# A change to a kernel

A Trainium2 kernel in raw Bass. Each change is traced through the code before it is run; then its result is given, and at the end why.

## The inputs

From the reference program:

~~~python
kernel_name = 'mk_adj_resnorm_d4_adj_r2_64a9f6'
~~~

The reference program's inputs, by name, type and shape:

~~~text
x: float32 [64, 128, 128]
adj: int32 [64, 128, 128]
nodemask: float32 [64, 128]
L0_gnn_W_fwd: float32 [128, 128]
L0_gnn_W_bwd: float32 [128, 128]
L0_gnn_W_loop: float32 [128, 128]
L0_gnn_Wg_fwd: float32 [128, 128]
L0_gnn_Wg_bwd: float32 [128, 128]
L0_gnn_Wg_loop: float32 [128, 128]
L0_gnn_b_fwd: float32 [39, 128]
L0_gnn_b_bwd: float32 [39, 128]
L0_gnn_b_loop: float32 [1, 128]
L0_gnn_bg_fwd: float32 [39, 128]
L0_gnn_bg_bwd: float32 [39, 128]
L0_gnn_bg_loop: float32 [1, 128]
L1_gnn_W: float32 [128, 128]
L1_gnn_a_1: float32 [128, 1]
L1_gnn_a_2: float32 [128, 1]
L1_gnn_a_12: float32 [128, 128]
L1_gnn_W_1: float32 [128, 128]
L1_gnn_W_2: float32 [128, 128]
L2_gnn_Wq: float32 [128, 128]
L2_gnn_bq: float32 [128]
L2_gnn_Wk: float32 [128, 128]
L2_gnn_bk: float32 [128]
L2_gnn_Wv: float32 [128, 128]
L2_gnn_bv: float32 [128]
L2_gnn_Wo: float32 [128, 128]
L2_gnn_bo: float32 [128]
L3_gnn_W: float32 [128, 128]
L3_gnn_a: float32 [32]
~~~

## The kernel

This version passes the check below. Parts that the changes do not touch are left out, as marked.

~~~python
from contextlib import ExitStack
import concourse.bass as bass
from concourse import mybir
F32 = mybir.dt.float32
BF16 = mybir.dt.bfloat16
I32 = mybir.dt.int32
ALU = mybir.AluOpType
ACT = mybir.ActivationFunctionType
AX = mybir.AxisListType
GRAPHS, N, D = 64, 128, 128
LAYERS = 4
G = 4
BATCHES = GRAPHS // G
W = G * D
HEADS = 8
HD = D // HEADS
HP = 32
HQ = 4
# ... lines 19 to 23 left out
def need(eng, sem, value):
    if not isinstance(value, int) or value > 0:
        eng.wait_ge(sem, value)
def need_or(eng, sem, value, before, count):
    if isinstance(value, int) and value <= 0:
# ... lines 29 to 35 stand in the diff
    return not isinstance(b, int) or 0 <= b < BATCHES
def every_batch(eng, body, before=False, after=0):
    for b in range(-1 if before else 0, BATCHES + after):
        body(b, b % 2, b // 2)
def later_layers(layer1, layer2, layer3):
    for t in range(BATCHES + 1):
        layer1(t)
    for t in range(-4, 0):
        layer2(t)
    for t in range(3):
        layer1(BATCHES + 1 + t)
        layer2(t)
    two_layers(layer2, layer3)
# ... lines 49 to 56 stand in the diff
    with ctx:
        def sb(name, shape, dt=F32):
            return ctx.enter_context(nc.sbuf_tensor(name, shape, dt))
        sems = {}
        def sem(name):
            if name not in sems:
                sems[name] = ctx.enter_context(nc.semaphore(name))
            return sems[name]
# ... lines 65 to 67 left out
        bank = [pair[i // 2][:, i % 2 * 512:i % 2 * 512 + 512] for i in range(8)]
        def cols(i, n=D):
            return slice(i * n, i * n + n)
        identf = sb("identf", [128, 128])
        identb = sb("identb", [128, 128], BF16)
        center = sb("center", [128, 128])
        headmask = sb("headmask", [128, HEADS])
        sel1 = sb("sel1", [128, HEADS * 128], BF16)
        sel2 = sb("sel2", [128, HEADS * 128], BF16)
# ... lines 77 to 96 left out
        bo3 = sb("bo3", [128, W], BF16)
# ... lines 98 to 113 left out
        wh_w = sb("wh_w", [128, D + 2 * HEADS])
        X = sb("X", [128, GRAPHS * D])
        mask1 = sb("mask1", [128, GRAPHS * N], BF16)
        mask2 = sb("mask2", [128, GRAPHS * N], BF16)
# ... lines 118 to 123 left out
        xT = [sb(f"xT{s}", [128, W]) for s in range(2)]
        yb = [sb(f"yb{s}", [128, W]) for s in range(4)]
# ... lines 126 to 128 left out
        loopm = [sb(f"loopm{s}", [128, W]) for s in range(2)]
        hg = [sb(f"hg{s}", [128, 2 * W]) for s in range(2)]
        vals = [sb(f"vals{s}", [128, W]) for s in range(2)]
        work = [sb(f"work{s}", [128, 2 * W]) for s in range(2)]
        uT = [hg[s][:, 0:W] for s in range(2)]
        y2 = [hg[s][:, W:2 * W] for s in range(2)]
        small_t = vals
        lk = [work[s][:, 0:W] for s in range(2)]
        e1 = loopm
        pT1 = [work[s][:, W:2 * W] for s in range(2)]
        elu = [sb(f"elu{s}", [128, W]) for s in range(2)]
        xw1 = [sb(f"xw1{s}", [128, W]) for s in range(2)]
        z1 = [sb(f"z1{s}", [128, W]) for s in range(2)]
# ... lines 142 to 146 left out
        arena = sb("arena", [128, 16 * W])
        adj = arena[:].bitcast(I32)
        P2 = [arena[:, cols(i, 2 * W)] for i in range(3)]
        pT2 = [arena[:, cols(3 + i, 2 * W)] for i in range(2)]
        kk = [arena[:, cols(5 + i, 2 * W)] for i in range(2)]
        on = [arena[:, cols(14 + i, W)] for i in range(2)]
        onT = y2[0]
        t3 = kk
        vx = [sb(f"vx{s}", [128, G * HEADS * HP]) for s in range(2)]
        nmx2 = [sb(f"nmx2{i}", [128, HEADS]) for i in range(2)]
        rd3 = [sb(f"rd3{i}", [128, HEADS]) for i in range(2)]
        oT = [sb(f"oT{i}", [128, 2 * N]) for i in range(2)]
        eT = [sb(f"eT{s}", [128, W], BF16) for s in range(2)]
        ep = sb("ep", [128, G * 128], BF16)
        block = ctx.enter_context(nc.Block())
        def v3(ap, a):
            return ap.rearrange("p (a c) -> p a c", a=a)
        def x_of(b):
            return X[:, bass.ts(b, W)]
        def adj_of(b):
            return adj[:, bass.ts(b, W)]
# ... lines 168 to 186 stand in the diff
            return len(prep) - 1
        add(hg_w["loop"][:, 0:D], nat["L0_gnn_W_loop"])
        p = add(gT["loop"][:], nat["L0_gnn_Wg_loop"])
        add(hg_w["loop"][:, D:2 * D], nat["L0_gnn_W_loop"], gT["loop"][:], p)
        first = len(prep)
# ... lines 192 to 209 left out
        def prep_copies(eng, copy, steps):
            for i in steps:
                dst = prep[i][0]
                eng.wait_ge(sem("prep_mm"), i + 1)
                copy(dst, bank[4 + i % 4][:, 0:dst.shape[-1]]).then_inc(sem("prep"), 1)
# ... lines 215 to 225 left out
        ga = sb("ga", [128, N], I32)[:]
# ... lines 227 to 234 left out
        def if_general(eng, body):
            eng.wait_ge(sem("flag_set"), 1)
            value = eng.value_load(flag[0:1, 0:1], min_val=0, max_val=1)
            with eng.If(value > 0):
                eng.wait_ge(sem("L0_norm_done"), BATCHES)
                body(eng)
                eng.wait_ge(sem("G_again"), 16 * BATCHES)
# ... lines 242 to 250 left out
        def general_sync(sp):
            def body(sp):
                def bias(r):
                    sp.wait_ge(sem("G_hg"), GRAPHS * (r + 1))
# ... lines 255 to 271 left out
                sp.wait_ge(sem("G_kept"), 16 * GRAPHS)
                for b in range(BATCHES):
                    sp.dma_start(v3(adj_of(b), G), t["adj"][bass.ts(b, G)].rearrange("g n m -> n g m")).then_inc(sem("G_again"), 16)
# ... lines 275 to 280 left out
        def general_dve(dve):
            def body(dve):
# ... lines 283 to 285 left out
                def bias(r):
                    dve.wait_ge(sem("G_onehot"), GRAPHS * (r + 1))
                    dve.wait_ge(sem("G_bias"), 64 * (r + 1))
                    nc.vector.tensor_scalar(rel[:], rel[:], 1.0, None, ALU.add).then_inc(sem("G_rel"), 1)
                def step(i, g, loop, r):
# ... lines 291 to 297 left out
                    nc.vector.tensor_scalar(onehot[:, N:2 * N], gaf, rel[:], None, ALU.is_equal).then_inc(sem("G_onehot"), 1)
# ... lines 299 to 332 left out
        def l3_weights(dve):
# ... lines 334 to 342 left out
            for part in range(3):
                at = slice(32 * part, 32 * part + 1)
                dve.wait_ge(sem("bo_set"), 2 + 2 * part)
                nc.vector.tensor_copy(bo_part[:], bo2[:]).then_inc(sem("bo_set"), 1)
                dve.wait_ge(sem("bo_set"), 3 + 2 * part)
                nc.vector.tensor_copy(v3(bo3[at, :], G), bo_part[at, :].unsqueeze(1).broadcast_to([1, G, D]))
                nc.vector.tensor_tensor(bo2[:], bo2[:], bo_part[:], ALU.subtract).then_inc(sem("bo_set"), 1)
# ... lines 350 to 355 left out
            nc.vector.tensor_reduce(a3_sum[:], v3(a3_prod[:], 2 * HEADS), AX.X, ALU.add).then_inc(sem("dve_set"), 1)
# ... lines 357 to 367 left out
        def general_pe(pe):
            pe.wait_ge(sem("top_set"), 1)
            nc.tensor.transpose(bank[7][0:1, 0:128], topmost[:], identf[:]).then_inc(sem("top_mm"), 1)
            def body(pe):
                def step(i, g, loop, r):
                    mm = nc.tensor.matmul
# ... lines 374 to 378 left out
                    if loop:
                        mm(bank[2][:, 0:2 * D], gxT, hg_w["loop"][:], start=True, stop=True).then_inc(sem("G_hg_mm"), 1)
                    else:
                        mm(bank[2][:, 0:2 * D], gxT, hg_w["fwd"][:], start=True, stop=True)
                        mm(bank[2][:, 2 * D:4 * D], gxT, hg_w["bwd"][:], start=True, stop=True).then_inc(sem("G_hg_mm"), 1)
                    pe.wait_ge(sem("G_vals"), i + 1)
                    if loop:
                        mm(bank[3][:, 0:D], onehot[:, N:2 * N], gvals[:, 0:D], start=True, stop=True).then_inc(sem("G_z_mm"), 1)
                    else:
                        mm(bank[3][:, 0:D], onehot[:, 0:N], gvals[:, 0:D], start=True, stop=False)
                        mm(bank[3][:, 0:D], onehot[:, N:2 * N], gvals[:, D:2 * D], start=False, stop=True).then_inc(sem("G_z_mm"), 1)
                general_steps(pe, step)
            if_general(pe, body)
        def general_pool(pool):
            def body(pool):
                def norm(g):
# ... lines 395 to 398 left out
                    nc.gpsimd.tensor_scalar(xg[:], yb[0][:, 0:D], gln[:, 0:1], gln[:, 2:3], ALU.add, ALU.mult)\
                      .then_inc(sem("G_norm"), 1)
                norm(0)
                with pool.Fori(1, GRAPHS) as g:
# ... lines 403 to 405 left out
        def _(sp):
            for b in range(BATCHES):
                sp.dma_start(v3(x_of(b), G), t["x"][bass.ts(b, G)].rearrange("g n d -> n g d"))\
                  .then_inc(sem(f"x_loaded{b}"), 16)
                sp.dma_start(v3(adj_of(b), G), t["adj"][bass.ts(b, G)].rearrange("g n m -> n g m"))\
                  .then_inc(sem(f"adj_loaded{b}"), 16)
            general_sync(sp)
            for b in range(BATCHES):
                sp.wait_ge(sem("L3_norm_done"), b + 1)
                sp.dma_start(out[bass.ts(b, G)].rearrange("g n d -> n g d"), v3(x_of(b), G)).then_inc(sem("stored"), 16)
            sp.wait_ge(sem("stored"), 16 * BATCHES)
        def norm_pow(pool, L, b, s, turn):
            pool.wait_ge(sem(f"L{L}_stats_done"), b + 1)
            nc.gpsimd.tensor_tensor(ln[s][:, 2 * G:3 * G], ln[s][:, G:2 * G], neghalf[:], ALU.pow)
            pool.drain()
        def norm_scale(L, b, s, graphs):
            for g in graphs:
                last = nc.gpsimd.tensor_scalar(x_of(b)[:, cols(g)], y_of(L, b)[:, cols(g)], ln[s][:, g:g + 1],
                                               ln[s][:, 2 * G + g:2 * G + g + 1], ALU.add, ALU.mult)
            if g == G - 1:
                last.then_inc(sem(f"L{L}_norm_done"), 1)
        def norm_pool(pool, L, b, s, turn):
            norm_pow(pool, L, b, s, turn)
# ... lines 429 to 436 stand in the diff
                    dve.wait_ge(sem(f"L{L - 1}_norm_done"), BATCHES - 1 + b)
            else:
                dve.wait_ge(sem(f"L{L}_norm_done"), b - 1)
        def stats_nodes(dve, L, b, s, graphs):
            dve.wait_ge(sem(f"L{L}_y_done"), b + 1)
            for g in graphs:
                nc.vector.bn_stats(bn[s][:, cols(g, 6)], y_of(L, b)[:, cols(g)])
        def stats_done(dve, L, s):
# ... lines 445 to 448 left out
            m = v3(mv[s][:], G)
            nc.vector.tensor_scalar(ln[s][:, 0:G], m[:, :, 0], -1.0, None, ALU.mult)
            nc.vector.tensor_scalar(ln[s][:, G:2 * G], m[:, :, 1], EPS, None, ALU.add)\
              .then_inc(sem(f"L{L}_stats_done"), 1)
        def stats_dve(dve, L, b, s):
            stats_nodes(dve, L, b, s, range(G))
            stats_done(dve, L, s)
        @block.gpsimd
        def _(pool):
# ... lines 458 to 461 left out
            nc.gpsimd.memset(sel1[:], 0.0)
            nc.gpsimd.memset(sel2[:], 0.0)
# ... lines 464 to 474 left out
            nc.gpsimd.tensor_copy(identb[:], identf[:]).then_inc(sem("ident"), 1)
            select(headmask[:], [[-HD, HEADS]], 0, ALU.is_ge, 0.0)
            select(headmask[:], [[HD, HEADS]], HD - 1, ALU.is_ge, 0.0, -1)
            for part in range(3):
                select(sel2[:].rearrange("p (h c) -> p h c", h=HEADS), [[-1, HEADS], [0, 128]], -32 * part)
                select(sel1[:].rearrange("p (h c) -> p h c", h=HEADS), [[-1, HEADS], [0, 128]], -32 * part - HEADS)
# ... lines 481 to 483 left out
            nc.gpsimd.memset(ep[:], 0.0).then_inc(sem("pool_ready"), 1)
            every_batch(pool, lambda b, s, turn: norm_pool(pool, 0, b, s, turn))
            general_pool(pool)
            def layer1(t):
# ... lines 488 to 491 left out
                if real(b):
                    p = v3(lk[b % 2], G)
                    pool.wait_ge(sem("L1_max"), b + 1)
                    nc.gpsimd.tensor_tensor(p, p, nm1[b % 2][:].unsqueeze(2).broadcast_to([128, G, N]), ALU.add)\
                      .then_inc(sem("L1_less_max"), 1)
                b = t - 3
                if real(b):
                    pool.wait_ge(sem("L1_elu"), b + 1)
                    nc.gpsimd.tensor_tensor(yb[b % 2][:], elu[b % 2][:], x_of(b), ALU.add)\
# ... lines 501 to 504 left out
            def layer2(t):
                if graph(t):
                    pool.wait_ge(sem("L2_max"), t + 1)
                    nc.gpsimd.tensor_tensor(v3(P2[t % 3], HEADS), v3(P2[t % 3], HEADS),
                                            nmx2[t % 2][:].unsqueeze(2).broadcast_to([128, HEADS, N]), ALU.add)\
                      .then_inc(sem("L2_less_max"), 1)
                b, j = t // G - 3, t % G
                if j == 3 and real(b):
                    norm_pow(pool, 2, b, b % 2, b // 2)
                    norm_scale(2, b, b % 2, (0, 1))
                if j == 0 and real(b - 1):
                    norm_scale(2, b - 1, (b - 1) % 2, (2, 3))
# ... lines 517 to 523 stand in the diff
                b, j = t // G, t % G
                if j == 0 and real(b - 2):
                    pool.wait_ge(sem("L3_on"), G * (b - 1))
                    y = y_of(3, b - 2)
                    nc.gpsimd.tensor_tensor(y[:], y[:], x_of(b - 2), ALU.add).then_inc(sem("L3_y_done"), 1)
# ... lines 529 to 533 left out
            later_layers(layer1, layer2, layer3)
        @block.scalar
        def _(act):
# ... lines 537 to 544 left out
            loads += [(a_cols[:, 0:1], col(t["L1_gnn_a_1"])), (a_cols[:, 1:2], col(t["L1_gnn_a_2"])),
# ... lines 546 to 548 left out
                      (a3_row[:], row(t["L3_gnn_a"], 2 * HD))]
            sems["n_params"] = 16 * len(loads)
            act.wait_ge(sem("pool_set"), 1)
            def layer0(b, s, turn):
                if real(b + 1):
                    act.wait_ge(sem("L0_xT_mm"), b + 2)
                    need(act, sem("L0_hg_mm"), b)
                    nc.scalar.copy(xT[1 - s][:], bank[0]).then_inc(sem("L0_xT"), 1)
# ... lines 557 to 573 left out
            nc.scalar.mul(qk_bias[:, 2:3], qk_bias[:, 0:1], HD ** -0.5).then_inc(sem("bq_scaled"), 1)
            prep_copies(act, nc.scalar.copy, range(first, len(prep)))
            general_act(act)
            def layer1(t):
# ... lines 578 to 598 left out
                if real(t):
# ... lines 600 to 603 left out
                    nc.scalar.copy(xT[t % 2][0:D - 1, :], bank[0][0:D - 1, :]).then_inc(sem("L1_xT"), 1)
                b = t - 2
                if real(b):
                    act.wait_ge(sem("L1_pT_mm"), b + 1)
                    need(act, sem("L1_z_mm"), b - 1)
                    nc.scalar.copy(pT1[b % 2], bank[4]).then_inc(sem("L1_pT"), 1)
# ... lines 610 to 614 left out
                if real(b):
# ... lines 616 to 619 left out
                    for i in range(2):
                        nc.scalar.copy(v3(y2x[s][:], G)[:, 2 * i:2 * i + 2, 0:D], v3(bank[3 + 2 * i], 2)[:, :, cols(1)])
                    for i in range(2):
                        last = nc.scalar.activation(v3(xw1[s][:, cols(i, 2 * D)], 2), v3(bank[3 + 2 * i], 2)[:, :, cols(0)],
                                                    ACT.Identity, bias=minus_one[:])
                    last.then_inc(sem("L1_xw"), 1)
            def layer2(t):
                b, j = t // G, t % G
                if j == 1 and real(b + 1):
# ... lines 629 to 634 stand in the diff
                    nc.scalar.copy(vx[b % 2][:].rearrange("p (a c) -> p a c", c=HP)[:, :, 0:HD],
                                   v3(bank[7], G * HEADS)).then_inc(sem("L2_v"), 1)
                if j == 2 and real(b + 1):
                    act.wait_ge(sem("L2_k_mm"), b + 2)
                    need(act, sem("L2_s_mm"), G * b)
                    if b == -1:
                        act.wait_ge(sem("kmask_set"), 2)
                        act.wait_ge(sem("mask2_made"), BATCHES)
                    k = kk[(b + 1) % 2].rearrange("p (g e n) -> p e g n", g=G, e=2)
                    for e in range(2):
                        last = nc.scalar.activation(k[:, e], v3(first_k(b), G), ACT.Identity, bias=bk2[:, e:e + 1],
                                                    scale=evenodd[:, e:e + 1])
                    last.then_inc(sem("L2_k"), 1)
                if j == 3 and real(b + 1):
                    act.wait_ge(sem("L2_q_mm"), b + 2)
                    need(act, sem("L2_s_mm"), G * b)
                    nc.scalar.activation(qT[(b + 1) % 2], first_q(b), ACT.Identity, bias=qk_bias[:, 2:3],
                                         scale=HD ** -0.5).then_inc(sem("L2_q"), 1)
# ... lines 653 to 659 stand in the diff
                    nc.scalar.activation(p, p, ACT.Exp).then_inc(sem("L2_exp"), 1)
                if graph(t - 2):
                    act.wait_ge(sem("L2_pT_mm"), t - 1)
                    need(act, sem("L2_pv_mm"), t - 3)
                    nc.scalar.copy(pT2[t % 2], pair[2]).then_inc(sem("L2_pT"), 1)
            def layer3(t):
                g = t - 4
                if graph(g):
                    act.wait_ge(sem("L3_pT_mm"), g + 1)
# ... lines 669 to 683 stand in the diff
                    nc.scalar.mul(t3[t % 2], pair[t % 2], ALPHA).then_inc(sem("L3_scaled"), 1)
                if graph(g):
# ... lines 686 to 701 stand in the diff
                nc.vector.memset(vx[s][:], 0.0)
            nc.vector.memset(bias3[:], 0.0).then_inc(sem("dve_set"), 1)
            dve.wait_ge(sem("dve_set"), 1)
            for s in range(2):
                nc.vector.memset(vx[s][:].rearrange("p (a c) -> p a c", c=HP)[:, :, HD:HD + 1], 1.0)
            prep_copies(dve, nc.vector.tensor_copy, range(first))
            dve.wait_ge(sem("L0_params"), 64)
            rest = hg_bias
            for part in range(3):
                row = slice(32 * part, 32 * part + 1)
                nc.vector.tensor_copy(bias_part[:], rest[:]).then_inc(sem("bias_split"), 1)
                dve.wait_ge(sem("bias_split"), 2 * part + 1)
                for i in range(2):
                    nc.vector.tensor_copy(bias3[row, cols(i, 2 * D)], bias_part[row, :])
                nc.vector.tensor_tensor(bias_rest[:], rest[:], bias_part[:], ALU.subtract).then_inc(sem("bias_split"), 1)
                dve.wait_ge(sem("bias_split"), 2 * part + 2)
                rest = bias_rest
            def layer0(b, s, turn):
                if real(b):
# ... lines 721 to 723 left out
                    nc.vector.tensor_scalar(mask1[:, bass.ts(b, W)], adj_of(b), 0.0, MASKED, ALU.is_le, ALU.mult)
                    dve.wait_ge(sem("L0_gate"), b + 1)
                    for i in range(2):
                        last = nc.vector.tensor_tensor(v3(vals[s][:, cols(i, 2 * D)], 2), v3(bank[1 + 3 * s + i], 4)[:, 0:4:2, :],
                                                       v3(hg[s][:, cols(i, 2 * D)], 2), ALU.mult)
                    last.then_inc(sem("L0_vals"), 1)
                if real(b - 1):
                    dve.wait_ge(sem("L0_z_mm"), b)
                    y_slot_free(dve, 0, b - 1)
                    nc.vector.scalar_tensor_tensor(yb[1 - s][:], bank[3], 0.0, x_of(b - 1), ALU.max, ALU.add)\
# ... lines 734 to 736 left out
            for s in range(2):
                nc.vector.memset(v3(y2x[s][:], G)[:, :, D:D + 1], 1.0)
                nc.vector.memset(xT[s][96:128, :], 1.0).then_inc(sem("ones_row"), 1)
            dve.wait_ge(sem("L0_top"), BATCHES)
# ... lines 741 to 744 left out
            def layer1(t):
                if real(t):
                    nc.vector.tensor_scalar(mask2[:, bass.ts(t, W)], adj_of(t), 0.0, MASKED, ALU.is_equal, ALU.mult)\
# ... lines 748 to 752 left out
                if real(b):
# ... lines 754 to 758 left out
                    nc.vector.tensor_reduce(nm1[s][:], v3(lk[s], G), AX.X, ALU.max, negate=True).then_inc(sem("L1_max"), 1)
# ... lines 760 to 766 left out
                if real(b):
                    s = b % 2
                    dve.wait_ge(sem("L1_z_mm"), b + 1)
                    nc.vector.reciprocal(rd1[s][:].rearrange("p (i g) -> p i g", i=2), v3(pair[3], 2)[:, :, D:2 * D + 2:D + 1])\
# ... lines 771 to 776 left out
            def layer2(t):
                b, j = t // G, t % G
                if graph(t):
                    p = P2[t % 3].rearrange("p (s e n) -> p s e n", s=4, e=2)
                    s = quad[:].rearrange("p (s e n) -> p s e n", s=4, e=4)[:, :, 0:2]
                    dve.wait_ge(sem("L2_s_mm"), t + 1)
# ... lines 783 to 788 stand in the diff
                    dve.wait_ge(sem("L2_masked"), t + 1)
                    need(dve, sem("L2_less_max"), t - 1)
                    nc.vector.tensor_reduce(nmx2[t % 2][:], v3(P2[t % 3], HEADS), AX.X, ALU.max, negate=True)\
                      .then_inc(sem("L2_max"), 1)
                g = t - 4
                if graph(g):
                    o = bank[7][:, 0:2 * N].rearrange("p (h c) -> p h c", h=HEADS)
                    dve.wait_ge(sem("L2_out_mm"), g + 1)
                    nc.vector.reciprocal(rd3[g % 2][:], o[:, :, HD]).then_inc(sem("L2_rden"), 1)
                    if g % G == 0:
                        need(dve, sem("L2_onT_mm"), g // G - 1)
                    dve.wait_ge(sem("L2_rden"), g + 1)
                    nc.vector.tensor_tensor(v3(on[g // G % 2][:, cols(g % G)], HEADS), o[:, :, 0:HD],
                                            rd3[g % 2][:].unsqueeze(2).broadcast_to([128, HEADS, HD]), ALU.mult)\
                      .then_inc(sem("L2_on"), 1)
                if j < 2 and real(b - 3):
                    stats_nodes(dve, 2, b - 3, (b - 3) % 2, (2 * j, 2 * j + 1))
                last = b - 2 == BATCHES - 1
                if j == (0 if last else 2) and real(b - 2):
                    dve.wait_ge(sem("L2_onT_mm"), b - 1)
                    need(dve, sem("L2_o_mm"), b - 2)
                    nc.vector.tensor_copy(onT, out_bank(b - 2)).then_inc(sem("L2_onT"), 1)
                if j == (1 if last else 3) and real(b - 2):
                    dve.wait_ge(sem("L2_o_mm"), b - 1)
                    y_slot_free(dve, 2, b - 2)
                    nc.vector.tensor_tensor(yb[b % 2][:], out_bank(b - 2), x_of(b - 2), ALU.add).then_inc(sem("L2_y_done"), 1)
            def layer3(t):
                g = t - 5
                o = bank[7][:, 2 * N:4 * N].rearrange("p (h c) -> p h c", h=HEADS)
                if graph(g):
# ... lines 819 to 821 left out
                    nc.vector.reciprocal(rd3[g % 2][:], o[:, :, HD]).then_inc(sem("L3_rden"), 1)
                    dve.wait_ge(sem("L3_rden"), g + 1)
                    nc.vector.tensor_tensor(v3(y_of(3, g // G)[:, cols(g % G)], HEADS), o[:, :, 0:HD],
# ... lines 825 to 844 stand in the diff
                if j == 3 and real(b - 2):
                    stats_done(dve, 3, b % 2)
                if graph(t - 1):
                    dve.wait_ge(sem("L3_leaky"), t)
                    need(dve, sem("L3_less_max"), t - 2)
                    nc.vector.tensor_reduce(nmx2[(t - 1) % 2][:], v3(p, HEADS), AX.X, ALU.max, negate=True)\
# ... lines 851 to 853 left out
            later_layers(layer1, layer2, layer3)
        @block.tensor
        def _(pe):
            mm = nc.tensor.matmul
            pe.wait_ge(sem("ident"), 1)
            pe.wait_ge(sem("L0_params"), 64)
            prep_pe(pe, range(first))
            def transposes(dst, src, n):
                for i in range(n):
                    last = nc.tensor.transpose(dst[:, cols(i)], src[:, cols(i)], identf[:])
                return last
            def layer0(b, s, turn):
                if real(b):
# ... lines 867 to 870 left out
                    for i in range(2):
                        mm(bank[1 + 3 * s + i], ones[:], bias3[:], start=True, stop=False)
                        for g in range(2):
                            last = mm(bank[1 + 3 * s + i][:, cols(g, 2 * D)], xT[s][:, cols(2 * i + g)], hg_w["loop"][:],
                                      start=False, stop=g == 1)
                    last.then_inc(sem("L0_hg_mm"), 1)
                if real(b + 1):
                    pe.wait_ge(sem(f"x_loaded{b + 1}"), 16)
                    need(pe, sem("L0_xT"), b + 1)
                    transposes(bank[0], x_of(b + 1), G).then_inc(sem("L0_xT_mm"), 1)
# ... lines 881 to 889 left out
            prep_pe(pe, range(first, len(prep)))
            general_pe(pe)
            def layer1(t):
                b = t - 1
                if real(b):
# ... lines 895 to 897 left out
                    mm(bank[1], bil[:], xT[s][:], start=True, stop=True).then_inc(sem("L1_u_mm"), 1)
                    need(pe, sem("L1_leaky"), b)
                    mm(bank[2], identb[:], mask1[:, bass.ts(b, W)], start=True, stop=False)
                if real(t):
                    pe.wait_ge(sem("L0_norm_done"), t + 1)
                    need(pe, sem("L1_xT"), t)
                    transposes(bank[0], x_of(t), G).then_inc(sem("L1_xT_mm"), 1)
                if real(b):
                    pe.wait_ge(sem("L1_uT"), b + 1)
                    for g in range(G):
                        last = mm(bank[2][:, cols(g)], uT[s][:, cols(g)], xT[s][:, cols(g)], start=False, stop=g == G - 1)
# ... lines 909 to 915 left out
                if real(b):
                    need_or(pe, sem("L1_xw"), b, sem("L0_y_done"), BATCHES)
                    for g in range(G):
                        last = mm(bank[3 + 2 * (g // 2)][:, cols(g % 2, 2 * D)], xT[s][:, cols(g)], w12c[:], start=True, stop=True)
                    last.then_inc(sem("L1_xw_mm"), 1)
                b = t - 2
                if real(b):
                    pe.wait_ge(sem("L1_pT"), b + 1)
                    pe.wait_ge(sem("L1_xw"), b + 1)
                    need(pe, sem("L1_z"), b)
# ... lines 926 to 937 stand in the diff
                pe.wait_ge(sem("L2_onT"), b + 1)
                if b == 0:
                    pe.wait_ge(sem("bo_set"), 8)
                mm(out_bank(b), ones[:], bo3[:], start=True, stop=False)
                for g in range(G):
                    last = mm(out_bank(b)[:, cols(g)], onT[:, cols(g)], oT_w[:], start=False, stop=g == G - 1)
                last.then_inc(sem("L2_o_mm"), 1)
            def layer2(t):
                b, j = t // G, t % G
                s = b % 2
                if graph(t):
                    if j == 0:
                        pe.wait_ge(sem("L2_k"), b + 1)
                        pe.wait_ge(sem("L2_q"), b + 1)
                    need(pe, sem("L2_masked"), t)
                    for i in range(4):
# ... lines 954 to 959 stand in the diff
                        last = mm(bank[7][:, cols(g)], xT[s][:, cols(g)], vT_w[:], start=True, stop=True)
                    last.then_inc(sem("L2_v_mm"), 1)
                if j == 2 and real(b + 1):
                    pe.wait_ge(sem("L2_xT"), b + 2)
                    need(pe, sem("L2_v"), b + 1)
                    need(pe, sem("L2_on"), t - 4)
                    mm(first_k(b), kT_w[:], xT[1 - s][:], start=True, stop=True).then_inc(sem("L2_k_mm"), 1)
                if j == 3 and real(b - 2) and b - 2 < BATCHES - 2:
                    back(b - 2)
                if j == 3 and real(b + 1):
                    pe.wait_ge(sem("L2_k"), b + 2)
                    if b < 0:
# ... lines 972 to 977 stand in the diff
                    need(pe, sem("L2_oT"), g)
                    if j == 0:
# ... lines 980 to 991 stand in the diff
                if graph(t - 2):
                    pe.wait_ge(sem("L2_exp"), t - 1)
                    need(pe, sem("L2_pT"), t - 2)
                    for i in range(2):
                        last = transposes(bank[4 + i], P2[(t - 2) % 3][:, cols(i, W)], HQ)
                    last.then_inc(sem("L2_pT_mm"), 1)
                g = t - 4
                if graph(g):
                    pe.wait_ge(sem("L2_oT"), g + 1)
                    need(pe, sem("L2_on"), g)
                    if j == 1 and real(b):
                        pe.wait_ge(sem("L2_v"), b + 1)
                    if j == 2 and real(b + 1):
# ... lines 1005 to 1010 stand in the diff
                    if b == 0:
                        pe.wait_ge(sem("L1_z"), BATCHES)
# ... lines 1013 to 1018 stand in the diff
                    need(pe, sem("L2_oT"), min(t - 2, GRAPHS))
                    project_out(b - 2)
# ... lines 1021 to 1043 stand in the diff
                    need(pe, sem("L3_on"), g)
                    if g % G == 0:
                        pe.wait_ge(sem("L3_v"), g // G + 1)
                    for h in range(HEADS):
                        last = mm(bank[7][HP * (h % 4):HP * (h % 4) + HP, cols(h // 4)],
                                  vx[g // G % 2][:, cols(HEADS * (g % G) + h, HP)], pT2[g % 2][:, cols(h)],
                                  start=True, stop=True)
# ... lines 1051 to 1084 stand in the diff
            later_layers(layer1, layer2, layer3)
def kernel(**inputs):
    import numpy as np
    import concourse.bacc as bacc
# ... lines 1089 to 1095 left out
    out = nc.dram_tensor("out", (GRAPHS, N, D), F32, kind="ExternalOutput").ap()
# ... lines 1097 to 1099 left out
~~~

## The check

Each version is built for the chip and then run in the instruction-level simulator with its race detector on. The run must end, and the outputs must be finite and agree with the reference within bounds. A version can fail by a data race, a semaphore race, a deadlock, NaN or inf, wrong values, a read of memory that it has not written, or a refusal by the build. The simulator fills memory that was never written with NaN and refuses most reads of bytes that still belong to an earlier tile.

## Change 1, to the kernel above

~~~diff
--- before.py
+++ after.py
@@ -29,7 +29,8 @@
         eng.wait_ge(before, count)
     else:
         eng.wait_ge(sem, value)
-AHEAD, BEHIND = 5, 13
+AHEAD, BEHIND = 4, 13
+LAP = 6
 def graph(t):
     return 0 <= t < GRAPHS
 def real(b):
@@ -49,8 +50,8 @@
 def two_layers(layer2, layer3):
     for t in range(3, GRAPHS):
         layer2(t)
-    for t in range(-AHEAD, GRAPHS + BEHIND):
-        layer2(GRAPHS + AHEAD + t)
+    for t in range(GRAPHS + BEHIND):
+        layer2(GRAPHS + t)
         layer3(t)
 def build(nc, t, out):
     ctx = ExitStack()
@@ -168,19 +169,21 @@
         def heads_of(mask, b, g):
             return mask[:, bass.ts(G * b + g, N)].unsqueeze(1).broadcast_to([128, HQ, N])
         def y_of(L, b):
-            return yb[b % 4 if L == 3 else b % 2]
+            return yb[(b + 2) % 4 if L == 3 else b % 2]
         def z_of(g, n):
             return bank[6 + g // 2][:, g % 2 * (D + 1):g % 2 * (D + 1) + n]
         def first_k(b):
             return bank[1] if b < 0 else bank[7]
         def first_q(b):
             return bank[5] if b < 0 else bank[7]
-        def early(t):
-            return bank[3] if t < 0 else bank[6]
+        def rows_of(t):
+            return P2[(t + GRAPHS) % 3]
+        def pv_bank(g):
+            return bank[6] if g < GRAPHS - 1 else bank[4]
         def proj(t):
             return bank[0] if t < 0 else bank[6]
         def out_bank(b):
-            return bank[6] if b < BATCHES - 2 else bank[4]
+            return bank[5] if b == BATCHES - 2 else bank[6]
         prep = []
         def add(dst, lhsT, rhs=None, after=-1):
             prep.append((dst, lhsT, rhs, after))
@@ -429,8 +432,8 @@
             norm_scale(L, b, s, range(G))
         def y_slot_free(dve, L, b):
             if L == 3:
-                if b < 2:
-                    dve.wait_ge(sem("L2_norm_done"), BATCHES - 1 + b)
+                if b in (2, 3):
+                    dve.wait_ge(sem("L2_norm_done"), BATCHES - 3 + b)
                 need(dve, sem("L3_norm_done"), b - 3)
             elif b < 2:
                 if L > 0:
@@ -517,7 +520,7 @@
             def layer3(t):
                 if graph(t - 1):
                     pool.wait_ge(sem("L3_max"), t)
-                    p = P2[(t - 1) % 3]
+                    p = rows_of(t - 1)
                     nc.gpsimd.tensor_tensor(v3(p, HEADS), v3(p, HEADS),
                                             nmx2[(t - 1) % 2][:].unsqueeze(2).broadcast_to([128, HEADS, N]), ALU.add)\
                       .then_inc(sem("L3_less_max"), 1)
@@ -629,6 +632,18 @@
                     act.wait_ge(sem("L2_xT_mm"), b + 2)
                     need(act, sem("L2_v_mm"), b)
                     nc.scalar.copy(xT[(b + 1) % 2][:], proj(t - 1)).then_inc(sem("L2_xT"), 1)
+                if t in (GRAPHS - 3, GRAPHS + 1):
+                    first = t - GRAPHS + 3 >> 2
+                    act.wait_ge(sem("L3_xT_mm"), first + 1)
+                    nc.scalar.copy(xT[first][:], bank[6]).then_inc(sem("L3_xT"), 1)
+                if t == GRAPHS - 1:
+                    act.wait_ge(sem("L3_eT_mm"), 1)
+                    nc.scalar.copy(eT[0][:], bank[7].bitcast(BF16)[:, 0:W]).then_inc(sem("L3_eT"), 1)
+                if t == GRAPHS:
+                    act.wait_ge(sem("L3_v_mm"), 1)
+                    act.wait_ge(sem("L2_pv_mm"), GRAPHS - G)
+                    nc.scalar.copy(vx[0][:].rearrange("p (a c) -> p a c", c=HP)[:, :, 0:HD],
+                                   v3(bank[7], G * HEADS)).then_inc(sem("L3_v"), 1)
                 if j == 1 and real(b):
                     act.wait_ge(sem("L2_v_mm"), b + 1)
                     need(act, sem("L2_pv_mm"), G * (b - 1))
@@ -653,7 +668,7 @@
                 if graph(t - 3):
                     act.wait_ge(sem("L2_pv_mm"), t - 2)
                     need(act, sem("L2_out_mm"), t - 4)
-                    nc.scalar.copy(oT[(t - 3) % 2][:], bank[6][:, 0:2 * N]).then_inc(sem("L2_oT"), 1)
+                    nc.scalar.copy(oT[(t - 3) % 2][:], pv_bank(t - 3)[:, 0:2 * N]).then_inc(sem("L2_oT"), 1)
                 if graph(t - 1):
                     act.wait_ge(sem("L2_less_max"), t)
                     p = P2[(t - 1) % 3]
@@ -669,15 +684,20 @@
                     need(act, sem("L3_pv_mm"), g - 1)
                     nc.scalar.copy(pT2[g % 2], pair[2]).then_inc(sem("L3_pT"), 1)
                 b, k = (t + AHEAD - 1) // G, (t + AHEAD - 1) % G
-                if real(b):
-                    if k == 0:
+                if real(b) and b > 0:
+                    if k == 0 and b > 1:
                         act.wait_ge(sem("L3_xT_mm"), b + 1)
                         need(act, sem("L3_v_mm"), b - 1)
-                        nc.scalar.copy(xT[b % 2][:], early(t - 1)).then_inc(sem("L3_xT"), 1)
+                        nc.scalar.copy(xT[b % 2][:], bank[6]).then_inc(sem("L3_xT"), 1)
                     if k == 2:
                         act.wait_ge(sem("L3_eT_mm"), b + 1)
                         need(act, sem("L3_s_mm"), G * (b - 1))
-                        nc.scalar.copy(eT[b % 2][:], early(t - 1).bitcast(BF16)[:, 0:W]).then_inc(sem("L3_eT"), 1)
+                        nc.scalar.copy(eT[b % 2][:], bank[6].bitcast(BF16)[:, 0:W]).then_inc(sem("L3_eT"), 1)
+                    if k == 3:
+                        act.wait_ge(sem("L3_v_mm"), b + 1)
+                        need(act, sem("L3_pv_mm"), G * (b - 1))
+                        nc.scalar.copy(vx[b % 2][:].rearrange("p (a c) -> p a c", c=HP)[:, :, 0:HD],
+                                       v3(bank[6], G * HEADS)).then_inc(sem("L3_v"), 1)
                 if graph(t):
                     act.wait_ge(sem("L3_s_mm"), t + 1)
                     need(act, sem("L3_leaky"), t - 1)
@@ -686,16 +706,22 @@
                     act.wait_ge(sem("L3_pv_mm"), g + 1)
                     need(act, sem("L3_out_mm"), g - 1)
                     nc.scalar.copy(oT[g % 2][:], bank[7][:, 0:2 * N]).then_inc(sem("L3_oT"), 1)
-                if k == 3 and real(b):
-                    act.wait_ge(sem("L3_v_mm"), b + 1)
-                    need(act, sem("L3_pv_mm"), G * (b - 1))
-                    nc.scalar.copy(vx[b % 2][:].rearrange("p (a c) -> p a c", c=HP)[:, :, 0:HD],
-                                   v3(early(t - 1), G * HEADS)).then_inc(sem("L3_v"), 1)
                 if graph(t - 2):
                     act.wait_ge(sem("L3_less_max"), t - 1)
-                    p = P2[(t - 2) % 3]
+                    p = rows_of(t - 2)
                     nc.scalar.activation(p, p, ACT.Exp).then_inc(sem("L3_exp"), 1)
             later_layers(layer1, layer2, layer3)
+        def split_e(dve, b, o):
+            e = v3(o[:, 0:G * 2 * HEADS], G)
+            dve.wait_ge(sem("L3_e_mm"), b + 1)
+            need(dve, sem("L3_eT_mm"), b)
+            for part in range(3):
+                at = v3(ep[:], G)[:, :, 32 * part:32 * part + 2 * HEADS]
+                need(dve, sem("L3_split"), 5 * b + 2 * part)
+                nc.vector.tensor_copy(at, e).then_inc(sem("L3_split"), 1)
+                if part < 2:
+                    dve.wait_ge(sem("L3_split"), 5 * b + 2 * part + 1)
+                    nc.vector.tensor_tensor(e, e, at, ALU.subtract).then_inc(sem("L3_split"), 1)
         @block.vector
         def _(dve):
             for s in range(2):
@@ -783,6 +809,8 @@
                     need(dve, sem("L2_pT_mm"), t - 2)
                     nc.vector.tensor_tensor(p, s, mask2[:, cols(t)].unsqueeze(1).unsqueeze(1).broadcast_to([128, 4, 2, N]), ALU.add)\
                       .then_inc(sem("L2_masked"), 1)
+                if t == GRAPHS - 2:
+                    split_e(dve, 0, bank[7])
                 if j == 2 and real(b - 3):
                     stats_done(dve, 2, (b - 3) % 2)
                 if graph(t):
@@ -825,20 +853,15 @@
                                             rd3[g % 2][:].unsqueeze(2).broadcast_to([128, HEADS, HD]), ALU.mult)\
                       .then_inc(sem("L3_on"), 1)
                 b, k = (t + AHEAD - 1) // G, (t + AHEAD - 1) % G
-                if k == 1 and real(b):
-                    e = v3(early(t - 1)[:, 0:G * 2 * HEADS], G)
-                    dve.wait_ge(sem("L3_e_mm"), b + 1)
-                    need(dve, sem("L3_eT_mm"), b)
-                    for part in range(3):
-                        at = v3(ep[:], G)[:, :, 32 * part:32 * part + 2 * HEADS]
-                        need(dve, sem("L3_split"), 5 * b + 2 * part)
-                        nc.vector.tensor_copy(at, e).then_inc(sem("L3_split"), 1)
-                        if part < 2:
-                            dve.wait_ge(sem("L3_split"), 5 * b + 2 * part + 1)
-                            nc.vector.tensor_tensor(e, e, at, ALU.subtract).then_inc(sem("L3_split"), 1)
+                if k == 1 and real(b) and b > 0:
+                    split_e(dve, b, bank[6])
                 b, j = t // G, t % G
                 if graph(t - 1):
-                    p = P2[(t - 1) % 3]
+                    p = rows_of(t - 1)
+                    if t <= 3:
+                        dve.wait_ge(sem("L2_pT_mm"), GRAPHS - 3 + t)
+                    if t <= 2:
+                        dve.wait_ge(sem("L2_less_max"), GRAPHS - 2 + t)
                     dve.wait_ge(sem("L3_scaled"), t)
                     need(dve, sem("L3_pT_mm"), t - 3)
                     nc.vector.tensor_tensor(p, pair[(t - 1) % 2], t3[(t - 1) % 2], ALU.max).then_inc(sem("L3_leaky"), 1)
@@ -926,12 +949,43 @@
                     for g in range(G):
                         last = mm(z_of(g, D + 1), pT1[b % 2][:, cols(g)], y2x[b % 2][:, cols(g, D + 1)], start=True, stop=True)
                     last.then_inc(sem("L1_z_mm"), 1)
+            def scores(t):
+                b, j = t // G, t % G
+                if not graph(t):
+                    return
+                if j == 0:
+                    pe.wait_ge(sem("L3_eT"), b + 1)
+                if t < 2:
+                    pe.wait_ge(sem("L2_masked"), GRAPHS)
+                need(pe, sem("L3_leaky"), t - 1)
+                for i in range(2):
+                    o = bank[2 * (t % 2) + i]
+                    mm(o, identb[:], heads_of(mask2, b, j), start=True, stop=False)
+                    mm(o, eT[b % 2][:, cols(j)], sel1[:, cols(i, HQ * 128)], start=False, stop=False)
+                    for h in range(HQ):
+                        last = mm(o[:, cols(h)], sel2[:, cols(HQ * i + h)], eT[b % 2][:, cols(j)],
+                                  start=False, stop=h == HQ - 1)
+                last.then_inc(sem("L3_s_mm"), 1)
+            def logit_terms(b, o):
+                for i in range(G):
+                    last = mm(o[:, cols(i, 2 * HEADS)], xT[b % 2][:, cols(i)], wh_w[:, D:], start=True, stop=True)
+                last.then_inc(sem("L3_e_mm"), 1)
+            def terms_back(b, o):
+                pe.wait_ge(sem("L3_split"), 5 * (b + 1))
+                for i in range(G):
+                    last = nc.tensor.transpose(o.bitcast(BF16)[:, cols(i)], ep[:, cols(i)], identb[:])
+                last.then_inc(sem("L3_eT_mm"), 1)
+            def values(b, o):
+                for i in range(G):
+                    last = mm(o[:, cols(i)], xT[b % 2][:, cols(i)], wh_w[:, 0:D], start=True, stop=True)
+                last.then_inc(sem("L3_v_mm"), 1)
             def back(b):
                 if b < BATCHES - 2:
                     need(pe, sem("L2_oT"), G * (b + 2))
+                elif b == BATCHES - 2:
+                    pe.wait_ge(sem("L2_pT"), GRAPHS)
                 else:
-                    pe.wait_ge(sem("L2_pT"), GRAPHS)
-                    need(pe, sem("L2_y_done"), b)
+                    pe.wait_ge(sem("L3_v"), 2)
                 pe.wait_ge(sem("L2_on"), G * (b + 1))
                 transposes(out_bank(b), on[b % 2], G).then_inc(sem("L2_onT_mm"), 1)
             def project_out(b):
@@ -954,6 +1008,17 @@
                         rows = slice(HP * i, HP * i + HP)
                         last = mm(bank[i][:, 0:2 * N], qT[s][rows, cols(j)], kk[s][rows, cols(j, 2 * N)], start=True, stop=True)
                     last.then_inc(sem("L2_s_mm"), 1)
+                if GRAPHS <= t < GRAPHS + LAP:
+                    scores(t - GRAPHS)
+                if t == GRAPHS - 2:
+                    pe.wait_ge(sem("L3_xT"), 1)
+                    pe.wait_ge(sem("L2_v"), BATCHES)
+                    pe.wait_ge(sem("L2_on"), t - 4)
+                    logit_terms(0, bank[7])
+                if t == GRAPHS:
+                    pe.wait_ge(sem("L3_eT"), 1)
+                    pe.wait_ge(sem("L2_on"), t - 4)
+                    values(0, bank[7])
                 if j == 1 and real(b):
                     need(pe, sem("L2_on"), t - 4)
                     for g in range(G):
@@ -972,6 +1037,9 @@
                         pe.wait_ge(sem("L1_xw"), BATCHES)
                     need(pe, sem("L2_on"), t - 4)
                     mm(first_q(b), qT_w[:], xT[1 - s][:], start=True, stop=True).then_inc(sem("L2_q_mm"), 1)
+                if t == GRAPHS - 1:
+                    pe.wait_ge(sem("L2_on"), t - 4)
+                    terms_back(0, bank[7])
                 g = t - 3
                 if graph(g):
                     pe.wait_ge(sem("L2_pT"), g + 1)
@@ -980,12 +1048,16 @@
                         need(pe, sem("L2_y_done"), b - 2)
                     if j == 1 and real(b + 1):
                         pe.wait_ge(sem("L2_xT"), b + 2)
+                    if t == GRAPHS - 3:
+                        pe.wait_ge(sem("L3_xT"), 1)
+                    if t == GRAPHS + 1:
+                        pe.wait_ge(sem("L3_xT"), 2)
                     if j == 3:
                         need(pe, sem("L2_onT"), b - 1)
                     if j == 3:
                         pe.wait_ge(sem("L2_v"), g // G + 1)
                     for h in range(HEADS):
-                        last = mm(bank[6][HP * (h % 4):HP * (h % 4) + HP, cols(h // 4)],
+                        last = mm(pv_bank(g)[HP * (h % 4):HP * (h % 4) + HP, cols(h // 4)],
                                   vx[g // G % 2][:, cols(HEADS * (g % G) + h, HP)], pT2[g % 2][:, cols(h)],
                                   start=True, stop=True)
                     last.then_inc(sem("L2_pv_mm"), 1)
@@ -1005,6 +1077,12 @@
                         pe.wait_ge(sem("L2_k"), b + 2)
                     if j == 3 and real(b + 1):
                         pe.wait_ge(sem("L2_q"), b + 2)
+                    if t == GRAPHS - 2:
+                        pe.wait_ge(sem("L3_split"), 5)
+                    if t == GRAPHS - 1:
+                        pe.wait_ge(sem("L3_eT"), 1)
+                    if t == GRAPHS:
+                        pe.wait_ge(sem("L3_v"), 1)
                     transposes(bank[7], oT[g % 2], 2).then_inc(sem("L2_out_mm"), 1)
                 if j == 0 and real(b + 1):
                     pe.wait_ge(sem("L1_norm_done"), b + 2)
@@ -1013,6 +1091,11 @@
                     need(pe, sem("L2_oT"), t - 2)
                     need(pe, sem("L2_y_done"), b - 2)
                     transposes(proj(t), x_of(b + 1), G).then_inc(sem("L2_xT_mm"), 1)
+                if t == GRAPHS - 4:
+                    pe.wait_ge(sem("L2_norm_done"), 1)
+                    pe.wait_ge(sem("L2_oT"), t - 2)
+                    pe.wait_ge(sem("L2_y_done"), b - 2)
+                    transposes(proj(t), x_of(0), G).then_inc(sem("L3_xT_mm"), 1)
                 if t == GRAPHS + 2:
                     back(BATCHES - 2)
                 if j == 3 and real(b - 2) and b - 2 < BATCHES - 1:
@@ -1021,23 +1104,11 @@
                 if t == GRAPHS + 4:
                     back(BATCHES - 1)
                 if t == GRAPHS + 5:
+                    pe.wait_ge(sem("L3_xT"), 3)
                     project_out(BATCHES - 1)
             def layer3(t):
-                b, j = t // G, t % G
-                if graph(t):
-                    if j == 0:
-                        pe.wait_ge(sem("L3_eT"), b + 1)
-                    need(pe, sem("L3_leaky"), t - 1)
-                    if t == 1:
-                        pe.wait_ge(sem("L3_xT"), 2)
-                    for i in range(2):
-                        o = bank[2 * (t % 2) + i]
-                        mm(o, identb[:], heads_of(mask2, b, j), start=True, stop=False)
-                        mm(o, eT[b % 2][:, cols(j)], sel1[:, cols(i, HQ * 128)], start=False, stop=False)
-                        for h in range(HQ):
-                            last = mm(o[:, cols(h)], sel2[:, cols(HQ * i + h)], eT[b % 2][:, cols(j)],
-                                      start=False, stop=h == HQ - 1)
-                    last.then_inc(sem("L3_s_mm"), 1)
+                if t >= LAP:
+                    scores(t)
                 g = t - 4
                 if graph(g):
                     pe.wait_ge(sem("L3_pT"), g + 1)
@@ -1051,34 +1122,33 @@
                     last.then_inc(sem("L3_pv_mm"), 1)
                 if graph(t - 3):
                     pe.wait_ge(sem("L3_exp"), t - 2)
-                    need_or(pe, sem("L3_pT"), t - 3, sem("L2_y_done"), BATCHES)
+                    need_or(pe, sem("L3_pT"), t - 3, sem("L2_y_done"), BATCHES - 1)
                     for i in range(2):
-                        last = transposes(bank[4 + i], P2[(t - 3) % 3][:, cols(i, W)], HQ)
+                        last = transposes(bank[4 + i], rows_of(t - 3)[:, cols(i, W)], HQ)
                     last.then_inc(sem("L3_pT_mm"), 1)
                 b, k = (t + AHEAD) // G, (t + AHEAD) % G
-                if real(b):
-                    o = early(t)
+                if real(b) and b > 0:
+                    o = bank[6]
                     if k == 0:
                         pe.wait_ge(sem("L2_norm_done"), b + 1)
-                        need_or(pe, sem("L3_v"), b, sem("L2_masked"), GRAPHS)
+                        pe.wait_ge(sem("L3_v"), b)
+                        if b == 1:
+                            pe.wait_ge(sem("L2_oT"), GRAPHS - 2)
+                        if b == 2:
+                            pe.wait_ge(sem("L2_onT"), BATCHES)
                         transposes(o, x_of(b), G).then_inc(sem("L3_xT_mm"), 1)
                     if k == 1:
                         pe.wait_ge(sem("L3_xT"), b + 1)
-                        if t == 0:
-                            pe.wait_ge(sem("L2_y_done"), BATCHES - 1)
-                        for i in range(G):
-                            last = mm(o[:, cols(i, 2 * HEADS)], xT[b % 2][:, cols(i)], wh_w[:, D:], start=True, stop=True)
-                        last.then_inc(sem("L3_e_mm"), 1)
+                        if b == 1:
+                            pe.wait_ge(sem("L2_oT"), GRAPHS - 1)
+                        if b == 2:
+                            pe.wait_ge(sem("L2_y_done"), BATCHES)
+                        logit_terms(b, o)
                     if k == 2:
-                        pe.wait_ge(sem("L3_split"), 5 * (b + 1))
-                        for i in range(G):
-                            last = nc.tensor.transpose(o.bitcast(BF16)[:, cols(i)], ep[:, cols(i)], identb[:])
-                        last.then_inc(sem("L3_eT_mm"), 1)
+                        terms_back(b, o)
                     if k == 3:
                         pe.wait_ge(sem("L3_eT"), b + 1)
-                        for i in range(G):
-                            last = mm(o[:, cols(i)], xT[b % 2][:, cols(i)], wh_w[:, 0:D], start=True, stop=True)
-                        last.then_inc(sem("L3_v_mm"), 1)
+                        values(b, o)
                 if graph(g):
                     pe.wait_ge(sem("L3_oT"), g + 1)
                     transposes(bank[7][:, 2 * N:4 * N], oT[g % 2], 2).then_inc(sem("L3_out_mm"), 1)
~~~

### Trace

1. The hunks in order.
- `AHEAD` 5→4; new `LAP = 6`.
- `two_layers`: layer2(64+t) is now paired with layer3(t), from t = 0.
- `y_of(3, b)` uses `yb[(b+2)%4]`. `early` is removed. `rows_of(t)` = `P2[(t+1)%3]`. `pv_bank(63)` = bank 4. `out_bank(14)` = bank 5, all others bank 6.
- `y_slot_free`: the `L2_norm_done` wait moves to b = 2, 3.
- Pool, ACT and DVE layer3 use `rows_of`.
- ACT layer2: `xT[0]` and `xT[1]` copies at t = 61 and 65, `eT[0]` at 63, `vx[0]` at 64; the `oT` copy reads `pv_bank`.
- ACT layer3: batch 0 is skipped, bank 6 is used, the `vx` copy moves up.
- `split_e` is factored out; batch 0 runs at t = 62 on bank 7. DVE gains `L2_pT_mm` and `L2_less_max` waits.
- PE: helpers `scores`, `logit_terms`, `terms_back`, `values`; `back(15)` waits `L3_v` 2; batch 0's layer 3 front moves into layer2 t = 60..64; `scores(0..5)` run inside layer2 t = 64..69; new waits.

2. Timeline. T is the layer2 index and layer3's t is T−64. PE front of batch b ≥ 1: k = 0..3 at t = 4b−4..4b−1. Batch 1 has xT_mm at T64, e at T65, eT_mm at T66, values at T67. Batch 2 has xT_mm at T68 and e at T69. ACT uses (t+3): b = 1, k = 0 at t = 1 is skipped, because layer2 T65 copies it (`first` = (65−64+3)>>2 = 1; at T61 it is 0). k = 2 falls at t = 3, k = 3 at t = 4, and b = 2, k = 0 at t = 5. The `L3_xT` counts stay in batch order.

3. Bank 6 at T60..T61. PE at T60 (b = 15) waits `L2_oT` 58 and `L2_y_done` 13, then transposes `x_of(0)`. pv(57) was copied out at count 58, and out_bank(12) was read at count 13. pv(58) at T61 waits `L3_xT` 1. Does `xT[0]` still have readers? Batch 14's v matmul ran at T57 on PE, ahead of the T60 transpose that ACT waits for. The Trainium skill, PSUM — Partial Sum Buffer, states that matmuls complete in program order. That covers it.

4. Bank 7 at T62..T64. `logit_terms(0)` waits `L2_v` 16 (ACT's T61 read) and `L2_on` 58 (graph 57). out(58) at T62 waits `L3_split` 5. DVE at T62 runs `split_e` ahead of its graph-58 block, so no cycle forms. `terms_back` at T63 waits `L2_on` 59, and out(59) waits `L3_eT` 1. ACT copies `eT` at the top of T63, needing only `terms_back`, which precedes pv(60) on PE. T64 follows the same pattern with `L2_on` 60 and `L3_v` 1. `vx[0]` was last read by pv(59), and `L2_pv_mm` 60 orders that.

5. `scores(0)` at T64 writes banks 0 and 1 after `L2_masked` 64, which is DVE's last `quad` read. `scores(1)` has the same wait for banks 2 and 3. ACT writes `t3[0]` = `kk[0]` after `L3_s_mm` 1, which follows every L2 score matmul on PE.

6. P2 slots. `rows_of(0)` = P2[1], last used by L2 graph 61 (61%3 = 1). Its transposes end at `L2_pT_mm` 62, and the wait at t = 1 is 61+1 = 62. t = 2 gives P2[2], graph 62, count 63. t = 3 gives P2[0], graph 63, count 64. `nmx2[0]` at t = 1 was last read by Pool for graph 62, `L2_less_max` 63 = 62+1. t = 2 needs 64. All match.

7. Bank 6 at T64..T67. The T64 transpose of `x_of(1)` waits `L2_oT` 62 (pv(61), issued at T64). ACT copies that at T64 after the `vx` copy. pv(62) at T65 waits `L3_xT` 2, and ACT copies at the top of T65. `logit_terms(1)` waits `L2_oT` 63. `xT[1]` was last read by v(15) at T61, earlier on PE. pv(63) at T66 goes to bank 4. ACT's read of `pair[2]` for graph 63 ends at `L2_pT` 64, which is pv's own wait `g + 1`. `back(14)` writes bank 5 after the same count. `terms_back(1)` and `values(1)` are chained by `L3_split` and `L3_eT`.

8. Banks 4 and 5 in layer 3. The first pT transposes (t = 3, T67) wait `L2_y_done` 15. DVE's y(14) comes at T67, j = 3, after `project_out(14)` earlier in T67. Does bank 4's `oT` copy of graph 63 finish first? `project_out(14)` waits `L2_oT` min(65, 64) = 64, and out(63) waits the same. Ordered.

9. Is there a cycle at T68? PE layer2(68): `scores(4)` needs `L3_leaky` 3 (DVE t = 3) and `L3_eT` 2 (ACT t = 3). Then `back(15)` waits `L3_v` 2, which ACT gives in layer3(4). Before that, ACT copies `pT2[0]` (needs `L3_pT_mm` 1, from T67), and the `vx[1]` copy needs `L3_v_mm` 2, also from T67. Neither depends on PE's T68, which explains the moved block. `vx[1]`'s last L2 reader is pv(63) at T66, ahead of `values(1)` on PE. `pT2[0]` was last read by pv(62), also earlier.

10. Bank 6 at T68..T69. PE layer3(4), k = 0, b = 2, waits `L2_onT` 16. DVE at T68 has b = 17, `last` true, j = 0, and copies `onT` after `L2_onT_mm` 16 and `L2_o_mm` 15. It is in DVE's layer2(68), so it is reachable. The transposes of `x_of(2)` follow. `project_out(15)` at T69 waits `L3_xT` 3, given in ACT layer3(5). ACT first copies `pT2[1]`, needing `L3_pT_mm` 2 from PE's layer3(4), which is already issued. ACT's layer2(69) has nothing live. `logit_terms(2)` waits `L2_y_done` 16, from DVE's layer2(69), j = 1. That closes it.

11. Bank 7 handover. The first L3 pv (t = 4, T68) writes bank 7 columns 0:256. DVE reads out(63) from those columns at T67 and raises `L2_on` 64. In the pv block, `need(pe, sem("L3_on"), 0)` is void. `back(15)` earlier in T68 waits `L2_on` G·16 = 64, so the write is ordered. `oT[0]` for L3 graph 0 follows PE's out(62) and out(63) by queue order through `L3_pv_mm`. `rd3` stays on DVE, with `L2_on` 64 upstream.

12. `yb` slots. L3 batch 0 uses `yb[2]` and batch 1 uses `yb[3]`, which layer 2 never touches. Batch 2 uses `yb[0]`, last used by L2 batch 14: wait 13+2 = 15. Batch 3 uses `yb[1]`: wait 16. Pool norms batch 14 at T71/72 and batch 15 at T75/76. DVE first writes batch 2 at g = 8, t = 13, T77. The call site of `y_slot_free(dve, 3, …)` is left out.

13. Shared `bn`, `mv` and `ln`. L2 stats for batch 15 run at T72..74 and Pool scales until T76. L3 `stats_done` for batch 0 is at t = 11 (T75) on slot 0. Pool's last L2 read of `ln[0]` is at T72, and it precedes Pool's `L3_y_done` add for batch 0 at t = 8, the same T. DVE waits on that count in `stats_nodes`. Batch 1's stats (slot 1) follow `L3_y_done` 2 at T76, after Pool's layer2(76) scale. `bn[0]`: L2 batch 14 finishes at T70, ahead of t = 8. The L3 `stats_nodes` call lines and the start of `stats_done` are left out.

14. Last trips. `scores(63)` runs at t = 63. Layer3 runs to t = 76; batch 15's stats are at t = 71 and its add at t = 68, both inside the range. The moved operands keep their former engines and dtypes.

15. Weighing. No unordered pair and no cycle appeared in the printed lines. The riskiest new access is the first L3 pv write into bank 7, closed by `pe.wait_ge(sem("L2_on"), G * (b + 1))` in `back(15)`. Next is the T68/T69 chain on bank 6, closed by `L3_v` 2, `L2_onT` 16 and `L3_xT` 3. The tighter overlap on `ln` rests on Pool's queue order and on some unseen lines, so a race remains possible there. The forecast is a pass.

Verdict before the run: it passes the check (chance of passing: 72 in 100).

### Result

The version passed the check. It also gave the right result on a Trainium2 chip.

## Why change 1 passed

A near version deadlocked:

~~~text
DeadlockException: Deadlock detected!
simulate(): machine quiescent with 13 timeline(s) still parked — deadlock:
  Core 0: PE waits for ACT, ACT waits for PE.
  The program has branches, so an instruction said to be still to come may never run.
  Core 0: PE is stuck at I-10016 (EventSemaphore, just before kernel.py:886): L3_v (Sem216) is 1 and must be >= 2. ACT I-2555 (TensorCopy, kernel.py:707) would add 1, but comes 1 instruction after I-2553, where ACT is stuck; 14 more instructions would add to it.
[cut]
~~~

From that version to this one:

~~~diff
--- before.py
+++ after.py
@@ -694,4 +694,9 @@
                         need(act, sem("L3_s_mm"), G * (b - 1))
                         nc.scalar.copy(eT[b % 2][:], bank[6].bitcast(BF16)[:, 0:W]).then_inc(sem("L3_eT"), 1)
+                    if k == 3:
+                        act.wait_ge(sem("L3_v_mm"), b + 1)
+                        need(act, sem("L3_pv_mm"), G * (b - 1))
+                        nc.scalar.copy(vx[b % 2][:].rearrange("p (a c) -> p a c", c=HP)[:, :, 0:HD],
+                                       v3(bank[6], G * HEADS)).then_inc(sem("L3_v"), 1)
                 if graph(t):
                     act.wait_ge(sem("L3_s_mm"), t + 1)
@@ -702,9 +707,4 @@
                     need(act, sem("L3_out_mm"), g - 1)
                     nc.scalar.copy(oT[g % 2][:], bank[7][:, 0:2 * N]).then_inc(sem("L3_oT"), 1)
-                if k == 3 and real(b) and b > 0:
-                    act.wait_ge(sem("L3_v_mm"), b + 1)
-                    need(act, sem("L3_pv_mm"), G * (b - 1))
-                    nc.scalar.copy(vx[b % 2][:].rearrange("p (a c) -> p a c", c=HP)[:, :, 0:HD],
-                                   v3(bank[6], G * HEADS)).then_inc(sem("L3_v"), 1)
                 if graph(t - 2):
                     act.wait_ge(sem("L3_less_max"), t - 1)
~~~

The tightest place is the handover of bank 6 at layer2 t = 68. `back(15)` makes PE wait with `pe.wait_ge(sem("L3_v"), 2)`, and the second increment comes from ACT's `vx[b % 2]` copy for b = 1, at layer3 t = 4 (k = 3). PE runs layer2(68) before layer3(4), so that copy must not stand behind an ACT wait that needs PE's layer3(4). The rule comes from the code: an engine reaches nothing past a wait that is not met.

In the near version the copy stood after the `oT` copy, whose wait `act.wait_ge(sem("L3_pv_mm"), g + 1)` with g = 0 needs the first layer 3 pv matmuls. PE issues those in layer3(4), behind `back(15)`. The message fits: "L3_v (Sem216) is 1 and must be >= 2", and I-2555, which would add 1, comes one instruction after I-2553, where ACT is stuck. I-2553 is likely the `L3_pv_mm` wait or its `oT` copy; the message does not name it. The first count is batch 0's copy at t = 64, and the "14 more" are batches 2 to 15.

This version places the `k == 3` block above the `L3_s_mm` wait and the `L3_pv_mm` wait of the `oT` copy. Ahead of it at t = 4 ACT needs only `L3_pT_mm` 1 and `L3_v_mm` 2, both raised by PE in layer3(3).

The trace in hindsight. Step 9 decided it: the `L3_v` 2 wait was traced to ACT's layer3(4), and both waits ahead of the copy were shown to be met from T67.

Step 13 is right in "Pool's last L2 read of `ln[0]` is at T72": Pool uses `b = t // G - 3`, so batch 14 is scaled at T71 and T72, which holds.

Steps 12 and 13 rested on left-out lines (the `y_slot_free(dve, 3, …)` call, the layer 3 `stats_nodes` call), and step 13 also on Pool's queue order. The pass settles the `ln` doubt for the race detector; the chip run gave the right result.

To carry over. When a change overlaps two layers and adds a wait on PE for a count raised by another engine, list every wait that stands ahead of that increment in the other engine's stream, and check that none of them needs, directly or through other engines, PE work that stands behind the new wait.
